# A change to a kernel

A Trainium2 kernel in raw Bass. Each change is traced through the code before it is run; then its result is given, and at the end why.

## The inputs

From the reference program:

~~~python
kernel_name = 'mk_gnn_resnorm_d4_gnn_r8_4827f5'
~~~

The reference program's inputs, by name, type and shape:

~~~text
x: float32 [1250, 768]
src: int32 [20000]
dst: int32 [20000]
edge_type_34: int32 [20000]
edge_weight1: float32 [20000, 1]
L0_gnn_W_ah: float32 [768, 768]
L0_gnn_b_ah: float32 [768]
L0_gnn_W0: float32 [768, 768]
L0_gnn_a_src0: float32 [4, 192]
L0_gnn_a_dst0: float32 [4, 192]
L0_gnn_b0: float32 [768]
L0_gnn_W1: float32 [768, 768]
L0_gnn_a_src1: float32 [4, 192]
L0_gnn_a_dst1: float32 [4, 192]
L0_gnn_b1: float32 [768]
L0_gnn_W2: float32 [768, 768]
L0_gnn_a_src2: float32 [4, 192]
L0_gnn_a_dst2: float32 [4, 192]
L0_gnn_b2: float32 [768]
L0_gnn_W_out: float32 [2304, 768]
L0_gnn_b_out: float32 [768]
L1_gnn_W: float32 [768, 768]
L1_gnn_b: float32 [768]
L2_gnn_W: float32 [64, 64]
L2_gnn_attn_l: float32 [1, 12, 64]
L2_gnn_attn_r: float32 [1, 12, 64]
L2_gnn_W_res: float32 [64, 64]
L3_gnn_W_rel: float32 [34, 768, 768]
L3_gnn_W_root: float32 [768, 768]
L3_gnn_b_rgcn: float32 [768]
L3_gnn_W_gcn: float32 [768, 768]
L3_gnn_b_gcn: float32 [768]
~~~

## The kernel

This version passes the check below. Parts that the changes do not touch are left out, as marked.

~~~python
from contextlib import ExitStack, contextmanager
import concourse.bass as bass
from concourse import mybir
F32 = mybir.dt.float32
F32R = mybir.dt.float32r
BF16 = mybir.dt.bfloat16
I32 = mybir.dt.int32
U16 = mybir.dt.uint16
ALU = mybir.AluOpType
ACT = mybir.ActivationFunctionType
AX = mybir.AxisListType.X
P = 128
N = 1250
NT = (N + P - 1) // P
NP = NT * P
D = 768
KC = D // P
HALF = D // 2
E = 20000
EP, ET = 125, 160
R = 34
RT = (E + R * (P - 1)) // P + 1
GT = 4
BG = (E + NT * (GT * P - 1)) // (GT * P)
BT = BG * GT
CW = NP + R
REC = 4
NONE = -1.0e30
# ... lines 29 to 31 left out
WORK = 5 * KC * D
WAYS = 8
class Steps:
    def __init__(self, eng, sem, carrier=None):
        self.eng, self.sem, self.base, self.k, self.carrier = eng, sem, 0, 0, carrier
# ... lines 37 to 40 left out
    def count(self, ins):
        ins.then_inc(self.sem, 1)
        self.k += 1
# ... lines 44 to 48 left out
    def loop(self, times, per):
        start = self.base + self.k
        with self.eng.Fori(0, times) as i:
            self.base, self.k = start + i * per, 0
            yield i
            assert self.k == per, (self.k, per)
        self.base, self.k = start + times * per, 0
def build(nc, a, out):
    ctx = ExitStack()
    with ctx:
        def sb(name, shape, dt=F32):
            return ctx.enter_context(nc.sbuf_tensor(name, shape, dt))
        def sem(name):
            return ctx.enter_context(nc.semaphore(name))
# ... lines 63 to 70 left out
        agg2_d = dram("agg2_d", (NP, D))
# ... lines 72 to 76 left out
        inv_d = dram("inv_d", (NP * R, 1))
        lrow_d = dram("lrow_d", (24 * NT, P))
        shift_d = dram("shift_d", (12, 3, NP), BF16)
        cnt = sb("cnt", [P, NT * NP], U16)
        ct = sb("ct", [P, NT * CW], U16)
        ident = sb("ident", [P, P])
        ones = sb("ones", [P, P])
# ... lines 84 to 90 left out
        dinv = sb("dinv", [P, NT])
# ... lines 92 to 94 left out
        with nc.sbuf_tensor("mask1", [P, NT * NP], BF16) as mask1, nc.sbuf_tensor("work", [P, WORK], F32) as work, \
             nc.sbuf_tensor("hbuf", [P, NT * (D + 12)], F32) as hbuf:
            pass
        with nc.sbuf_tensor("xsplit7", [P, 8 * D], F32R) as xsplit7:
# ... lines 99 to 104 left out
        ps = ctx.enter_context(nc.psum_tensor("ps", [P, 8, 512], F32))
        psf = ps[:, :, :].rearrange("p b n -> p (b n)")
        cnt3 = cnt[:, :].rearrange("p (j n) -> p j n", j=NT)
        mask1v = mask1[:, :].rearrange("p (j n) -> p j n", j=NT)
        ct3 = ct[:, :].rearrange("p (j n) -> p j n", j=NT)
        mask2v = ct[:, :].bitcast(BF16).rearrange("p (j n) -> p j n", j=NT)
        drec3 = drec[:, :].rearrange("p (k c) -> p k c", c=REC)
        class Carve:
            def __init__(self, region, size):
                self.region, self.size, self.at = region, size, 0
# ... lines 115 to 126 left out
        def meet(eng):
            meetings[eng] = meetings.get(eng, 0) + 1
            eng.drain().then_inc(met, 1)
            eng.wait_ge(met, 5 * meetings[eng])
# ... lines 131 to 135 left out
        class Dense:
            def __init__(self, name, rows, weights, w_at, rows_at, xt_at, bias=None, bias_at=None, beside=None, split=None, single=False, pieces=1):
                self.split = split
                self.single, self.pieces = single, pieces
                self.beside = beside
                self.rows, self.w, self.K = rows, weights, len(rows)
                self.w_at, self.rows_at, self.xt_at = w_at, rows_at, xt_at
                self.bias, self.bias_at = bias, bias_at
                self.pick = f"w_in{dense_counts['stages'] % 2}"
                dense_counts["stages"] += 1
                self.w_in, self.rows_in = dense_sems[self.pick], dense_sems["rows_in"]
                self.turned = dense_sems["turned"]
                self.taken = dense_sems["taken"]
                self.product = dense_sems["product"]
                self.emptied = dense_sems["emptied"]
                K, nw = self.K, 16 * (self.K * pieces + (bias is not None))
                self.b = dict(dense_counts)
                for key, more in ((self.pick, nw), ("rows_in", 16 * K * (NT // 2)), ("turned", K * (NT + 2)), ("taken", K * NT),
                                  ("product", NT + 2), ("emptied", NT + 2)):
                    dense_counts[key] += more
                self.all_turned = dense_counts["turned"]
                self.all_products = dense_counts["product"]
# ... lines 158 to 185 left out
            def multiply(self, pe):
# ... lines 187 to 192 left out
                def turn(i, u, r):
# ... lines 194 to 196 left out
                    if K > 1 and q >= 2:
                        pe.wait_ge(self.taken, self.b["taken"] + 2 * K * i + q - 1)
# ... lines 199 to 201 left out
                    last.then_inc(self.turned, 1)
                def times(i, u):
                    j = 2 * i + u
                    pe.wait_ge(self.taken, self.b["taken"] + K * (j + 1))
                    pe.wait_ge(self.emptied, self.b["emptied"] + j + 1)
# ... lines 207 to 240 left out
            def multiply_single(self, pe, between):
                pe.wait_ge(self.turned, self.b["turned"] + 0)
                pe.wait_ge(self.product, self.b["product"])
                pe.sem_inc(self.turned, 2)
                pe.sem_inc(self.product, 2)
                def turn(j):
# ... lines 247 to 250 left out
                    last.then_inc(self.turned, 1)
                def times(j):
                    pe.wait_ge(self.emptied, self.b["emptied"] + j + 2)
# ... lines 254 to 263 left out
                for j in range(NT):
                    pe.wait_ge(self.taken, self.b["taken"] + j + 1)
# ... lines 266 to 269 left out
            def take(self, act, i, u, col=None, step=None):
                K, j = self.K, 2 * i + u
                act.wait_ge(self.product, self.b["product"] + j + 1)
                for r in range(K):
                    q = K * u + r
                    act.wait_ge(self.turned, self.b["turned"] + 2 * K + 2 * K * i + q + 1)
# ... lines 276 to 288 left out
                    ins.then_inc(self.taken, 1)
# ... lines 290 to 296 left out
            def low_rows(self, v, i, u):
                _, _, xhi, xlo, (_, s_x), n = self.split
                v.wait_ge(self.taken, self.b["taken"] + 2 * i + u + 1)
# ... lines 300 to 318 left out
        class Norm:
            used = 0
            def __init__(self):
                self.var, self.root = norm_var, norm_root
                self.b = NT * Norm.used
                Norm.used += 1
            def vector(self, v, step, z, j):
# ... lines 326 to 331 left out
                v.tensor_scalar(small[:, 14:15], mv[:, 1:2], EPS_LN, None, ALU.add).then_inc(self.var, 1)
# ... lines 333 to 335 left out
            def scalar(self, act, j):
                act.wait_ge(self.var, self.b + j + 1)
                act.activation(small[:, 15:16], small[:, 14:15], ACT.Sqrt).then_inc(self.root, 1)
# ... lines 339 to 370 left out
        s_h = [sem(f"h_out{u}") for u in range(2)]
        s_recs = sem("records_in")
        W_AH = Dense("ah", [a["x"]], [a["L0_gnn_W_ah"]], w_slots[0], rows1, xt1, a["L0_gnn_b_ah"], brow1, single=True)
        W_H = [Dense(f"h{l}", [xa_d], [a[f"L0_gnn_W{l}"]], w_slots[(l + 1) % 2], rows1, xt1, single=(l == 2)) for l in range(3)]
# ... lines 375 to 382 left out
        s_vecs, s_hready, s_hread = sem("attention_vectors_in"), sem("h_tile_ready"), sem("h_tile_read")
        def sp_phase1(sp):
# ... lines 385 to 399 left out
            for l in range(3):
                if l:
                    sp.wait_ge(W_AH.product, (W_AH if l == 1 else W_H[0]).all_products)
                    W_H[l].load(sp)
                sp.wait_ge(W_AH.turned, (W_AH if l == 0 else W_H[l - 1]).all_turned)
                W_H[l].stream(sp)
        def act_phase1(act, step):
            act.sem_inc(W_AH.emptied, 2)
            for u in range(2):
                act.sem_inc(s_x1[u], 16)
                act.sem_inc(s_h[u], 16)
            def empty_x1(j, u, i):
# ... lines 412 to 414 left out
                act.sem_inc(W_AH.emptied, 1)
                act.dma_start(xa_d[bass.ds(j * P, P), :], outs1[:, u, 0:D]).then_inc(s_x1[u], 16)
# ... lines 417 to 423 left out
            for l in range(3):
                act.sem_inc(W_H[l].emptied, 2)
                def empty_h(j, u, i):
                    act.wait_ge(W_H[l].product, W_H[l].b["product"] + j + 3)
                    act.wait_ge(s_h[u], 16 * (i + 1) + 16 * l * (NT // 2))
                    act.wait_ge(s_hread, NT * l + j + 1)
# ... lines 430 to 433 left out
                    act.sem_inc(W_H[l].emptied, 1)
                    act.sem_inc(s_hready, 1)
                    act.dma_start(h_d[l][bass.ds(j * P, P), :], outs1[:, u, :]).then_inc(s_h[u], 16)
                W_H[l].take_and_empty(act, step.loop, 4, empty_h)
        WITH_TILE = 2
        def pe_phase1(pe):
            pe.wait_ge(s_const, 2)
            def offsets(j):
                if j == 1:
                    pe.wait_ge(s_rowsum, 1)
                    pe.matmul(ps[:, 4, HALF:HALF + R + NT], tri[0:EP, :], small[0:EP, 0:R + NT], start=True, stop=True)
                    pe.matmul(ps[:, 5, HALF:HALF + R + NT], ones[0:EP, :], small[0:EP, 0:R + NT], start=True, stop=True).then_inc(s_offs, 1)
            W_AH.multiply_single(pe, offsets)
            pe.wait_ge(s_offtaken, 1)
            for s in W_H[0:2]:
                s.multiply(pe)
            pe.sem_inc(s_ctp, 2)
            def counts(j):
# ... lines 452 to 462 stand in the diff
            src, dst, typ = (edges[:, k, :] for k in range(3))
            step(v.tensor_scalar(ibuf[:, 0, :], dst, 7, None, ALU.arith_shift_right))
# ... lines 465 to 519 left out
            v.sem_inc(s_hread, 2)
            def projected(l, j, u):
                v.wait_ge(s_hready, NT * l + j + 1)
                project(v, step, outs1[:, u, :].rearrange("p (h c) -> p h c", h=4)[:, :, 0:192], avecs[l], prod1, lr0[l], j, 4)
                v.sem_inc(s_hread, 1)
# ... lines 525 to 528 left out
            v.sem_inc(s_cta, 2)
            v.wait_ge(s_recs, 16)
            dve_compare(v, 0, 0)
            for j in range(NT):
                for k in range(WITH_TILE * j, WITH_TILE * (j + 1)):
                    dve_compare(v, k + 1, (k + 1) % 2)
                    dve_add(v, step, k)
                    if k == WITH_TILE * j:
                        projected(2, j, j % 2)
            k0 = WITH_TILE * NT
            pairs = (BG - 1 - k0) // 2
# ... lines 540 to 550 stand in the diff
            step(g.memset(ident[:, :], 0.0))
            step(g.affine_select(out=ident[:, :], in_=ident[:, :], compare_op=ALU.not_equal, fill=1.0,
                                 base=0, pattern=[[-1, P]], channel_multiplier=1))
            step(g.affine_select(out=tri[:, :], in_=ones[:, :], compare_op=ALU.is_gt, fill=0.0,
                                 base=0, pattern=[[1, P]], channel_multiplier=-1))
            step(g.iota(iota[:, :], [[1, NP]], base=0, channel_multiplier=0))
# ... lines 557 to 567 left out
            g.dma_start(drec[:, :], dstrec_d.rearrange("(p k) c -> p (k c)", p=P)).then_inc(s_recs, 16)
            scatter(g, 0)
            step(g.memset(relrec[:, 2 * RT:], 0))
            g.dma_start(relrec[:, 0:2 * RT], relrec_d.rearrange("(p k) c -> p (k c)", p=P)).then_inc(s_recs, 16)
            g.wait_ge(s_recs, 32)
        def scatter(g, which):
            before = 0 if which == 1 else 16 * (ET // WAYS)
            for t in range(ET):
                w = t % WAYS
                if before or t >= WAYS:
                    g.wait_ge(s_scat[w], before + 16 * (t // WAYS))
# ... lines 579 to 581 left out
            for w in range(WAYS):
                g.wait_ge(s_scat[w], before + 16 * (ET // WAYS))
        c2 = Carve(hbuf, NT * (D + 12))
        oh_t = c2(2 * GT * P, BF16).rearrange("p (u n) -> p u n", u=2 * GT)
        oh_s = c2(2 * GT * CW, BF16).rearrange("p (u n) -> p u n", u=2 * GT)
# ... lines 587 to 593 stand in the diff
                    group(2 * i + u, u)
            if BG % 2:
                group(BG - 1, 0)
        def dve_compare(v, k, u):
            v.wait_ge(s_ctp, k + 1)
            slots = slice(GT * u, GT * (u + 1))
            dr = drec3[:, bass.ds(GT * k, GT), :]
            v.tensor_tensor(oh_t[:, slots, :], iota[:, 0:P].unsqueeze(1).to_broadcast([P, GT, P]),
                            dr[:, :, 1].unsqueeze(2).to_broadcast([P, GT, P]), ALU.is_equal)
            v.tensor_tensor(oh_s[:, slots, NP:CW], iota[:, 0:R].unsqueeze(1).to_broadcast([P, GT, R]),
                            dr[:, :, 2].unsqueeze(2).to_broadcast([P, GT, R]), ALU.is_equal)
# ... lines 605 to 628 stand in the diff
        s_crow = sem("count_rows")
        s_row, s_rused, s_cout = sem("plain_rows"), sem("plain_rows_used"), sem("counts_copied")
        s_cturn = sem("counts_turned")
        s_inv = sem("inverse_counts")
        s_invd = sem("inverse_counts_stored")
        s_deg = sem("degrees")
        s_root = sem("degree_roots")
        def dve_phase3(v, step):
# ... lines 637 to 670 stand in the diff
                act.wait_ge(s_rused, j + 1)
# ... lines 672 to 683 stand in the diff
                    turned(2 * i + u, u)
# ... lines 685 to 694 stand in the diff
            last.then_inc(att_sems[0][0], 1)
        def act_lr_rows(act, n, lrt):
            act.wait_ge(att_sems[0][0], n)
            act.activation(lrt[0:12 * NT, :], ps[0:12 * NT, 7, 0:2 * P], ACT.Copy).then_inc(att_sems[0][1], 1)
# ... lines 699 to 703 left out
        att_sems = ([sem(f"att_{n}") for n in ("columns_turned", "columns_copied", "rows_stored")],
                    *([sem(f"att_{n}{u}") for u in range(k)] for n, k in (("l_row_in", 2), ("r_row_in", 2), ("shift_row_in", 2),
                                                                         ("features_in", 3), ("head_stored", 2))),
# ... lines 707 to 716 stand in the diff
                self.b0 = 6 if self.narrow else 3
                self.tpb = NT // self.banks
                cv = Carve(work, WORK)
                self.Lb = [cv(N) for _ in range(2)]
                self.Rb = [cv(N)]
                self.lrt = cv(2 * P)
                self.Rb.append(cv(N))
                self.p = [cv(NP) for _ in range(3)]
                self.junk = cv(N)
                self.o = [cv(NT * C) for _ in range(2)]
                if self.narrow:
                    self.flat = cv(NP)[0:C + 1, :]
                    self.feat = lambda h, s: ft[:, s, h * (C + 1):(h + 1) * (C + 1)]
                else:
                    h5 = Carve(hbuf, NT * (D + 12))
                    self.slots = [h5(NT * (C + 1)).rearrange("p (j c) -> p j c", j=NT) for _ in range(3)]
                    self.feat = lambda h, s: self.slots[h % 3][:, s, :]
                self.l2, self.r4 = cv(24 * NT), cv(24 * NT)
                self.mh = [cv(NT) for _ in range(2)]
# ... lines 736 to 741 stand in the diff
                H, T = self.H, NT * self.H
                self.at = {"l_row": 8 * H, "r_row": 8 * H, "shift_row": 8 * H, "stored": 8 * H, "cols": 1, "max": T, "c": H, "c_out": 16 * H,
                           "relu": 3 * T, "add": 3 * T, "exp": 3 * T, "p": T, "agg": T, "free": 5 * H, "out": H}
                if not self.narrow:
                    self.at = {n: 0 for n in self.at}
                (self.rows, self.s_L, self.s_R, self.s_c_in, self.s_feat, self.s_stored, self.s_cols, self.s_max, self.s_c, self.s_c_out,
                 self.s_relu, self.s_add, self.s_exp, self.s_p, self.s_agg, self.s_free, self.s_out, self.s_flat, self.s_back,
# ... lines 749 to 755 stand in the diff
                        sp.wait_ge(self.s_max, self.at["max"] + NT * (h - 1))
                    sp.dma_start(self.Lb[h % 2], self.row(self.columns[h][0])).then_inc(self.s_L[h % 2], 16)
                def r_row(h):
                    if h >= 2:
                        sp.wait_ge(self.s_relu, self.at["relu"] + 3 * NT * (h - 1))
                    sp.dma_start(self.Rb[h % 2], self.row(self.columns[h][1])).then_inc(self.s_R[h % 2], 16)
                def features(h):
                    if self.narrow:
                        return
                    if h >= 3:
# ... lines 766 to 771 stand in the diff
                                 allow_slow_non_contiguous=True).then_inc(self.s_c_out, 16)
                    sp.wait_ge(self.s_c_out, self.at["c_out"] + 16 * (h + 1))
                    if h >= 2:
# ... lines 775 to 785 stand in the diff
                    if h + 3 < H:
                        l_row(h + 3)
                    if h + 1 < H:
                        r_row(h + 1)
                    if h + 2 < H:
                        features(h + 2)
                        shift(h + 2)
            def pool(self, g, beside=lambda h: None):
                C = self.C
                for h in range(self.H):
                    beside(h)
                    g.wait_ge(self.s_out, self.at["out"] + h + 1)
                    dram, h0 = self.outs[h]
                    g.dma_start(dram.rearrange("(j p) n -> p j n", p=P)[:, :, h0 * C:(h0 + 1) * C],
# ... lines 800 to 806 stand in the diff
                        return
                    h, j = divmod(t, NT)
                    if j == 0:
                        v.wait_ge(self.s_L[h % 2], self.at["l_row"] + 16 * (h // 2 + 1))
                    if t:
                        v.wait_ge(self.s_max, self.at["max"] + t)
                    step.carry()
                    v.tensor_tensor_reduce(self.junk, self.mask[:, j, 0:N], self.Lb[h % 2], 1.0, NONE, ALU.add, ALU.max,
                                           self.mh[h % 2][:, j:j + 1]).then_inc(self.s_max, 1)
                    if j == NT - 1:
                        shifts(h)
                def shifts(h):
# ... lines 819 to 826 left out
                    if h >= 2:
                        v.wait_ge(self.s_c_out, self.at["c_out"] + 16 * (h - 1))
# ... lines 829 to 832 left out
                    v.tensor_tensor(b[2], self.d, b[1], ALU.subtract).then_inc(self.s_c, 1)
                def weigh(q):
                    p = self.p[q % 3]
                    v.wait_ge(self.s_exp, self.at["exp"] + 3 * (q + 1))
                    v.scalar_tensor_tensor(p[:, 0:N], p[:, 0:N], 1.0, cnt3[:, q % NT, 0:N], ALU.min, ALU.mult).then_inc(self.s_p, 1)
                def evict(h):
# ... lines 839 to 849 left out
                    for b in range(self.banks):
                        ins = v.tensor_tensor(o[:, b], acc[:, b, :, 0:C], den[:, b].unsqueeze(2).to_broadcast([P, self.tpb, C]), ALU.mult)
                        ins.then_inc(self.s_free, 1)
                    v.wait_ge(self.s_free, self.at["free"] + self.banks * (h + 1))
                    v.sem_inc(self.s_out, 1)
                step.count(v.tensor_scalar(self.l2, lr[:, 0:24 * NT], SLOPE, None, ALU.mult))
# ... lines 856 to 869 stand in the diff
            def pe(self, pe):
                H, C = self.H, self.C
                def add(q):
# ... lines 873 to 875 left out
                    def piece(b, c0, c1):
                        if s == 0 and b == 0:
                            pe.wait_ge(self.s_c_in[h % 2], self.at["shift_row"] + 16 * (h // 2 + 1))
# ... lines 879 to 891 left out
                def total(q):
# ... lines 893 to 898 left out
                    if self.narrow:
                        for k, n0 in enumerate(range(0, NP, 512)):
                            n1 = min(NP, n0 + 512)
# ... lines 902 to 910 left out
                    for dt in range(NT):
# ... lines 912 to 914 left out
                        last = pe.matmul(ps[:, self.b0 + b, t * (C + 1):(t + 1) * (C + 1)], p[:, dt * P:(dt + 1) * P], self.feat(h, s),
                                         start=(s == 0 and t == 0), stop=(s == NT - 1), skip_group_check=True)
                        if dt == NT - 1:
# ... lines 918 to 927 stand in the diff
                for q in range(NT * H):
# ... lines 929 to 934 stand in the diff
                    if q >= NT * H:
                        return
                    h, s = divmod(q, NT)
                    c0, c1 = self.CUTS[b]
                    if s == 0 and b == 0:
                        act.wait_ge(self.s_R[h % 2], self.at["r_row"] + 16 * (h // 2 + 1))
# ... lines 941 to 943 left out
                    act.activation(ps[:, b, 0:c1 - c0], self.Rb[h % 2][:, c0:c1], ACT.Relu, bias=lr[:, col:col + 1]).then_inc(self.s_relu, 1)
                def exponent(q, b):
# ... lines 946 to 950 left out
                    act.wait_ge(self.s_add, self.at["add"] + 3 * q + b + 1)
                    act.activation(self.p[q % 3][:, c0:c1], ps[:, b, 0:c1 - c0], ACT.Exp, bias=self.l2[:, col:col + 1], scale=1.0 - SLOPE)\
                       .then_inc(self.s_exp, 1)
                def sums_out(h):
# ... lines 955 to 957 left out
                    for k, n0 in enumerate(range(0, NP, 512)):
                        n1 = min(NP, n0 + 512)
                        act.activation(self.flat[:, n0:n1], ps[0:self.C + 1, 3 + k, 0:n1 - n0], ACT.Copy).then_inc(self.s_flat, 1)
                act.wait_ge(self.s_primed, 6 if self.narrow else 3)
# ... lines 962 to 967 stand in the diff
                    relu(q + 1, 0)
                    exponent(q, 2)
                    relu(q + 1, 1)
                    relu(q + 1, 2)
                    if self.narrow and q >= NT and q % NT == 1:
# ... lines 973 to 979 stand in the diff
        def gather_inverses(g, first, last):
            for k in range(first, last):
                g.indirect_dma_start(out=invs[:, k:k + 1], out_offset=None, in_=inv_d,
                                     in_offset=bass.IndirectOffsetOnAxis(relrec[:, 2 * k + 1:2 * k + 2], 0)).then_inc(s_invs, 16)
        def store_tiles(g, step, ready, slots, dst, stored, before=0):
            def store(j, u):
                g.wait_ge(ready, before + j + 1)
                step.carry()
                n = tile_rows(j) if dst is out else P
                g.dma_start(dst[bass.ds(j * P, n), :], slots[0:n, u, :]).then_inc(stored[u], 16)
# ... lines 990 to 994 left out
            for u in range(2):
                g.wait_ge(stored[u], 8 * before + 16 * (NT // 2))
# ... lines 997 to 1047 left out
        def dve_wout(v, step):
            def split(l, c):
# ... lines 1050 to 1053 left out
                step(v.tensor_tensor(wsplit[:, at + KC * D:at + KC * D + D], w, wsplit[:, at:at + D].bitcast(F32), ALU.subtract))
                if c == KC - 1:
# ... lines 1056 to 1061 stand in the diff
                for j in range(2):
# ... lines 1063 to 1068 stand in the diff
                        split(l + 1, c)
                    if l == 0:
                        v.wait_ge(s_b4, 16 * NT)
                    v.wait_ge(d.product, d.b["product"] + j + 3)
                    step(v.tensor_tensor(halves(z), d.psum(j % 2), halves(z), ALU.add))
                    v.sem_inc(d.emptied, 1)
# ... lines 1075 to 1088 left out
        conv_sems = {n: sem("conv_" + n) for n in ("b_in", "g", "cols", "agg", "emptied", "ready", "w_split", "x_low", "g_high", "cols_low")}
        conv_sems.update(x_in=two("conv_x_in"), stored=two("conv_stored"))
        class Convolution:
            def __init__(self, turn, rows, weight, bias, x_dram, out_dram):
                self.bias, self.out_dram, self.n = bias, out_dram, turn
                whi, wlo, glo = (wsplit[:, 0:KC * D], wsplit[:, KC * D:2 * KC * D], wsplit[:, 2 * KC * D:2 * KC * D + NT * D])
                xhi, xlo = (xsplit[:, k * 2 * D:(k + 1) * 2 * D].rearrange("p (u n) -> p u n", u=2) for k in range(2))
                xp, wp = Carve(xplain[:, :], NT * NP // 2 - 4 * D), Carve(wplain[:, :], KC * D)
                self.dense = Dense("conv", [rows], [weight], work[:, 3 * KC * D:4 * KC * D].rearrange("p (c n) -> p c n", c=KC),
                                   xp(2 * D).rearrange("p (u r n) -> p u r n", u=2, r=1),
                                   xp(2 * D).rearrange("p (u c n) -> p u c n", u=2, c=KC),
                                   split=(whi, wlo, xhi, xlo, (conv_sems["w_split"], conv_sems["x_low"]), turn))
                self.col, self.col_lo = ([wsplit[:, (2 * k + u) * NP:(2 * k + u + 1) * NP].rearrange("p (s n) -> p s n", s=NT)
                                          for u in range(2)] for k in range(2))
                self.g, self.g_lo = hsplit[:, 0:NT * D], glo
                self.brow = wp(D)
                self.xs = wp(2 * D).rearrange("p (u n) -> p u n", u=2)
                self.z = wp(2 * D).rearrange("p (u n) -> p u n", u=2)
                self.s_ghi, self.s_collo = conv_sems["g_high"], conv_sems["cols_low"]
                self.x_dram = x_dram
                self.x_in, self.stored = conv_sems["x_in"], conv_sems["stored"]
                self.s_b_in, self.s_g, self.s_cols, self.s_ready = (conv_sems[n] for n in ("b_in", "g", "cols", "ready"))
                self.s_agg, self.s_emptied = conv_sems["agg"], conv_sems["emptied"]
                self.at = turn * NT
                self.at2 = turn * (NT + 2)
                self.norm = Norm()
            def sp(self, sp):
                self.dense.stream(sp)
                sp.dma_start(self.brow, self.bias.partition_broadcast(P)).then_inc(self.s_b_in, 16)
                with sp.Fori(0, NT // 2) as i:
                    for u in range(2):
                        j = 2 * i + u
                        sp.wait_ge(self.s_emptied, self.at2 + j + 1)
                        sp.dma_start(self.xs[:, u, :], self.x_dram[bass.ds(j * P, P), :]).then_inc(self.x_in[u], 16)
            def act(self, act, step):
# ... lines 1124 to 1129 left out
                def column(j, u):
                    act.wait_ge(self.s_agg, self.at2 + j + 1)
                    act.activation(self.col[u], cnt3[:, :, bass.ds(j * P, P)], ACT.Copy).then_inc(self.s_cols, 1)
# ... lines 1133 to 1156 left out
            def dve(self, v, step):
                v.sem_inc(self.dense.emptied, 2)
# ... lines 1159 to 1161 left out
                def low_g(j, u):
# ... lines 1163 to 1165 left out
                    v.sem_inc(d.emptied, 1)
# ... lines 1167 to 1175 left out
                def low_column(j, u):
                    v.wait_ge(self.s_cols, self.at + j + 1)
# ... lines 1178 to 1221 left out
        def sp_heads(sp):
# ... lines 1223 to 1228 left out
            with sp.Fori(0, NT // 2) as i:
                for u in range(2):
                    j = 2 * i + u
                    sp.wait_ge(s_turn5, j + 1)
                    sp.dma_start(rows5[:, u, :], x2_d[bass.ds(j * P, P), :]).then_inc(s_rows5[u], 16)
# ... lines 1234 to 1260 left out
        def act_heads(act, step):
# ... lines 1262 to 1264 left out
            with step.loop(NT // 2, 4) as i:
# ... lines 1266 to 1271 left out
                for u in range(2):
                    j = 2 * i + u
                    act.wait_ge(s_res5[u], 16 * (i + 1))
                    for hf in range(2):
                        act.wait_ge(s_prod5, 2 * j + hf + 3)
                        for b, n in ((0, 2), (1, 1)):
                            blocks = ps[:, 4 + 2 * hf + b, 0:n * 2 * P].rearrange("p (c k m) -> p c k m", k=2, m=P)
                            head = 6 * hf + 4 * b
                            act.activation(hbuf[:, bass.ds(j * (D + 12) + head * 65, 65 * 2 * n)].rearrange("p (c h m) -> p c h m", h=2, m=65)[:, :, :, 0:64],
                                           blocks[:, :, 0, :].rearrange("p c (h m) -> p c h m", h=2), ACT.Copy)
                            ins = act.activation(res5[:, u, head * 64:head * 64 + n * P].rearrange("p (c m) -> p c m", m=P),
                                                 blocks[:, :, 1, :], ACT.Copy)
                        step(ins)
                        act.sem_inc(s_free5, 1)
# ... lines 1286 to 1292 stand in the diff
                step.count(v.tensor_tensor(blk, blk, ident[:, :], op))
            step.wait()
# ... lines 1295 to 1299 left out
        def sp_join(sp):
            W_ROOT.load(sp)
            def parts(j, u, i):
                if not isinstance(i, int) or i:
                    sp.wait_ge(s_st6[u], 16 * i)
                for t, src in zip(in6, (agg2_d, res_d, x2_d)):
                    sp.dma_start(t[:, u, :], src[bass.ds(j * P, P), :]).then_inc(s_in6[u], 16)
# ... lines 1307 to 1347 left out
        def dve_rel(v, step):
            v.sem_inc(s_split7, 1)
            with step.loop(R // 2, 2 * KC) as i:
                for u in range(2):
# ... lines 1352 to 1355 left out
                    for c in range(KC):
# ... lines 1357 to 1359 left out
                        ins = v.tensor_tensor(wlo7[:, at:at + D], w, whi7[:, at:at + D].bitcast(F32), ALU.subtract)
                    ins.then_inc(s_split7, 1)
        def pool_rel(g, step):
# ... lines 1363 to 1371 left out
            g.wait_ge(W_ROOT.turned, W_ROOT.all_turned)
# ... lines 1373 to 1380 left out
        def pe_rel(pe):
# ... lines 1382 to 1384 left out
            def turn(u, gathers, k):
# ... lines 1386 to 1415 left out
        def act_rel(act, step):
# ... lines 1417 to 1419 left out
            def empty(j, u, i):
                act.wait_ge(W_ROOT.product, W_ROOT.b["product"] + j + 3)
                step(act.activation(halves(hbuf[:, bass.ds(j * D, D)]), W_ROOT.psum(u), ACT.Copy))
                act.sem_inc(W_ROOT.emptied, 1)
# ... lines 1424 to 1436 left out
            def store(k, u, stores):
# ... lines 1438 to 1442 left out
                act.dma_start(msg_d[bass.ds(k * P, P), :], msg7[:, u % 2, :]).then_inc(s_msgst[u % 2], 16)
# ... lines 1444 to 1482 left out
        def pe_sum(pe):
            def group(k, u, gathers):
# ... lines 1485 to 1487 left out
                pe.wait_ge(s_g8[u], 16 * GT * gathers)
# ... lines 1489 to 1500 left out
        def dve_sum(v, step):
            v.tensor_copy(rows8, drec3[:, :, 3]).then_inc(s_idx8, 1)
            def select(k, u):
                if not isinstance(k, int) or k >= 2:
                    v.wait_ge(s_sum8, k - 1)
                v.tensor_tensor(sel8[:, GT * u:GT * (u + 1), :], iota[:, 0:P].unsqueeze(1).to_broadcast([P, GT, P]),
                                drec3[:, bass.ds(GT * k, GT), 1].unsqueeze(2).to_broadcast([P, GT, P]), ALU.is_equal).then_inc(s_sel8, 1)
            def add(k, u):
# ... lines 1509 to 1529 left out
        block = ctx.enter_context(nc.Block())
        @block.sync
# ... lines 1532 to 1542 stand in the diff
            sp_wout(sp)
            meet(sp)
            conv1.sp(sp)
# ... lines 1546 to 1559 left out
            meet(sp)
        @block.tensor
# ... lines 1562 to 1568 stand in the diff
                d.multiply(pe)
            meet(pe)
            conv1.pe(pe)
            meet(pe)
# ... lines 1573 to 1578 stand in the diff
            meet(pe)
            pe_sum(pe)
# ... lines 1581 to 1584 left out
        @block.scalar
        def _(act):
# ... lines 1587 to 1593 stand in the diff
            meet(act)
            conv1.act(act, step)
# ... lines 1596 to 1598 left out
            act_lr_rows(act, 2, att2.lrt)
# ... lines 1600 to 1607 left out
        @block.vector
        def _(v):
# ... lines 1610 to 1617 stand in the diff
            conv1.dve(v, step)
            meet(v)
# ... lines 1620 to 1622 left out
            att2.dve(v, step)
            meet(v)
            self_loops(v, step, ALU.add)
            v.sem_inc(W_ROOT.emptied, 2)
# ... lines 1627 to 1633 left out
            meet(v)
        @block.gpsimd
# ... lines 1636 to 1642 stand in the diff
            pool_wout(g, step)
            meet(g)
# ... lines 1645 to 1678 left out
~~~

## The check

Each version is built for the chip and then run in the instruction-level simulator with its race detector on. The run must end, and the outputs must be finite and agree with the reference within bounds. A version can fail by a data race, a semaphore race, a deadlock, NaN or inf, wrong values, a read of memory that it has not written, or a refusal by the build. The simulator fills memory that was never written with NaN and refuses most reads of bytes that still belong to an earlier tile.

## Change 1, to the kernel above

~~~diff
--- before.py
+++ after.py
@@ -452,11 +452,16 @@
                 for k in range(WITH_TILE * j, WITH_TILE * (j + 1)):
                     pe_group(pe, k, k % 2)
             W_H[2].multiply_single(pe, counts)
-            with pe.Fori(0, (BG - WITH_TILE * NT) // 2) as i:
-                for u in range(2):
-                    pe_group(pe, 2 * i + WITH_TILE * NT + u, u)
-            for k in range(BG - (BG - WITH_TILE * NT) % 2, BG):
-                pe_group(pe, k, k % 2)
+            first = WITH_TILE * NT
+            pe_group(pe, first, 0)
+            pe.wait_ge(s_hread, 2 + 3 * NT)
+            pe_lr_rows(pe, 1)
+            pe.wait_ge(W_H[2].emptied, W_H[2].b["emptied"] + NT + 2)
+            with pe.Fori(0, (BG - 1 - first) // 2) as i:
+                for u in (1, 0):
+                    pe_group(pe, 2 * i + first + 2 - u, u, alternate=True)
+            for k in range(BG - (BG - 1 - first) % 2, BG):
+                pe_group(pe, k, k % 2, alternate=True)
         def dve_phase1(v, step):
             v.wait_ge(s_edges, 48)
             v.wait_ge(s_const, 2)
@@ -540,11 +545,11 @@
             with step.loop(pairs, 2) as i:
                 for u in range(2):
                     dve_compare(v, 2 * i + k0 + u + 1, 1 - u)
-                    dve_add(v, step, 2 * i + k0 + u)
+                    dve_add(v, step, 2 * i + k0 + u, u)
             for k in range(k0 + 2 * pairs, BG):
                 if k + 1 < BG:
                     dve_compare(v, k + 1, (k + 1) % 2)
-                dve_add(v, step, k)
+                dve_add(v, step, k, k % 2)
         def pool_phase1(g, step):
             step(g.memset(ones[:, :], 1.0))
             g.sem_inc(s_const, 1)
@@ -587,7 +592,7 @@
         s_oh = sem("onehots")
         s_ctp = sem("count_products")
         s_cta = sem("counts_added")
-        counted = psf[:, 4 * 512:4 * 512 + CW]
+        counted = [psf[:, b * 512:b * 512 + CW] for b in (4, 0)]
         def group_loop(fori, group):
             with fori(BG // 2) as i:
                 for u in range(2):
@@ -605,24 +610,27 @@
             for w in range(GT):
                 one = drec3[:, bass.ds(GT * k + w, 1), :].rearrange("p k c -> p (k c)")
                 v.tensor_scalar(oh_s[:, GT * u + w, 0:NP], iota[:, :], one[:, 0:1], None, ALU.is_equal).then_inc(s_oh, 1)
-        def dve_add(v, step, k):
+        def dve_add(v, step, k, u=0):
             if isinstance(k, int) and k == 0:
                 v.wait_ge(s_tables, 1)
             b = v.value_load(group_dst[0:1, bass.ds(k, 1)], min_val=0, max_val=NT - 1)
             v.wait_ge(s_ctp, k + 3)
             c = ct[:, bass.ds(b * CW, CW)]
-            step(v.tensor_tensor(c, counted, c, ALU.add))
+            step(v.tensor_tensor(c, counted[u], c, ALU.add))
             v.sem_inc(s_cta, 1)
-        def pe_group(pe, k, u):
-            pe.wait_ge(s_cta, k + 2)
+        def pe_group(pe, k, u, alternate=False):
+            pe.wait_ge(s_cta, k + (1 if alternate else 2))
+            sums = counted[u if alternate else 0]
             for w in range(GT):
                 pe.wait_ge(s_oh, GT * k + w + 1)
                 for n0 in range(0, CW, 512):
                     n1 = min(n0 + 512, CW)
-                    last = pe.matmul(counted[:, n0:n1], oh_t[:, GT * u + w, :], oh_s[:, GT * u + w, n0:n1],
+                    last = pe.matmul(sums[:, n0:n1], oh_t[:, GT * u + w, :], oh_s[:, GT * u + w, n0:n1],
                                      start=(w == 0), stop=(w == GT - 1))
             last.then_inc(s_ctp, 1)
         c3 = Carve(work, WORK)
+        c3(4 * KC * D)
+        turned_ps = [psf[:, 3 * 512 + u * NP:3 * 512 + (u + 1) * NP] for u in range(2)]
         crow = c3(2 * NP).rearrange("p (u n) -> p u n", u=2)
         deg = c3(NT)
         inv = c3(NT * R).rearrange("p (j r) -> p j r", j=NT)
@@ -637,34 +645,36 @@
             step(v.tensor_scalar(inv, ct3[:, :, NP:CW], 1.0, None, ALU.max))
             step(v.reciprocal(inv, inv))
             v.sem_inc(s_inv, 1)
+            step(v.tensor_reduce(deg, ct3[:, :, NP:CW], AX, ALU.add))
+            step(v.tensor_scalar(deg, deg, 1.0, None, ALU.add))
+            v.sem_inc(s_deg, 1)
             v.sem_inc(s_rused, 2)
-            with step.loop(NT // 2, 8) as i:
-                for u in range(2):
-                    j = 2 * i + u
-                    row, c = crow[:, u, :], ct[:, bass.ds(j * CW, NP)]
-                    v.wait_ge(s_row, j + 1)
-                    dg = crow[:, u, bass.ds(j * P, P)]
-                    step(v.tensor_tensor(dg, dg, ident[:, :], ALU.add))
-                    v.sem_inc(s_crow, 1)
-                    step.count(v.tensor_scalar(mask1[:, bass.ds(j * NP, NP)], row, 0.0, NONE, ALU.is_equal, ALU.mult))
-                    step.count(v.tensor_scalar(ct[:, bass.ds(j * CW, NP)].bitcast(BF16), c, 0.0, NONE, ALU.is_equal, ALU.mult))
-                    step(v.tensor_reduce(deg[:, bass.ds(j, 1)], row, AX, ALU.add))
-                    v.sem_inc(s_rused, 1)
-            v.sem_inc(s_deg, 1)
-            v.wait_ge(s_root, 1)
-            step(v.reciprocal(dinv[:, :], dinv[:, :]))
+        def dve_mask(v, step, j):
+            row = crow[:, j % 2, :]
+            v.wait_ge(s_row, j + 1)
+            dg = row[:, j * P:(j + 1) * P]
+            step(v.tensor_tensor(dg, dg, ident[:, :], ALU.add))
+            v.sem_inc(s_crow, 1)
+            step(v.tensor_scalar(mask1[:, j * NP:(j + 1) * NP], row, 0.0, NONE, ALU.is_equal, ALU.mult))
+            v.sem_inc(s_rused, 1)
+        def dve_mask2(v, step, j):
+            c = ct[:, j * CW:j * CW + NP]
+            step.count(v.tensor_scalar(c.bitcast(BF16), c, 0.0, NONE, ALU.is_equal, ALU.mult))
         def pe_phase3(pe):
             pe.sem_inc(s_cturn, 2)
-            pe.wait_ge(s_hread, 2 + 3 * NT)
-            pe_lr_rows(pe, 1)
+            pe.wait_ge(s_cta, 2 + BG)
+            att0.prime(pe)
             with pe.Fori(0, NT // 2) as i:
                 for u in range(2):
                     j = 2 * i + u
                     pe.wait_ge(s_crow, j + 1)
                     pe.wait_ge(s_cout, j + 1)
-                    for s in range(NT):
-                        last = pe.transpose(psf[:, u * 2048 + s * P:u * 2048 + (s + 1) * P], crow[:, u, s * P:(s + 1) * P], ident[:, :])
+                    for k, s in enumerate((0, 1, 2, 3, 4, 5, 6, 7, 8, 9) if u == 0 else (2, 3, 4, 5, 6, 7, 8, 9, 0, 1)):
+                        if k == 8:
+                            pe.wait_ge(s_cout, j + 2)
+                        last = pe.transpose(turned_ps[u][:, s * P:(s + 1) * P], crow[:, u, s * P:(s + 1) * P], ident[:, :])
                     last.then_inc(s_cturn, 1)
+            pe.wait_ge(s_cout, 2 + NT)
         def act_phase3(act):
             def row(j, u):
                 act.wait_ge(s_cturn, j + 1)
@@ -672,12 +682,14 @@
                 act.activation(crow[:, u, :], ct[:, bass.ds(j * CW, NP)], ACT.Copy).then_inc(s_row, 1)
             def turned(j, u):
                 act.wait_ge(s_cturn, j + 3)
-                act.activation(cnt3[:, :, bass.ds(j * P, P)], psf[:, u * 2048:u * 2048 + NP].rearrange("p (s n) -> p s n", n=P), ACT.Copy)\
+                act.activation(cnt3[:, :, bass.ds(j * P, P)], turned_ps[u].rearrange("p (s n) -> p s n", n=P), ACT.Copy)\
                    .then_inc(s_cout, 1)
             act.sem_inc(s_cout, 2)
             act_lr_rows(act, 1, att0.lrt)
             act.wait_ge(s_cta, 2 + BG)
             row(0, 0)
+            act.wait_ge(s_deg, 1)
+            act.activation(dinv[:, :], deg, ACT.Sqrt).then_inc(s_root, 1)
             with act.Fori(0, NT // 2 - 1) as i:
                 for u in range(2):
                     row(2 * i + u + 1, 1 - u)
@@ -685,10 +697,6 @@
             row(NT - 1, 1)
             turned(NT - 2, 0)
             turned(NT - 1, 1)
-            act.wait_ge(s_deg, 1)
-            act.activation(dinv[:, :], deg, ACT.Sqrt).then_inc(s_root, 1)
-            for u in range(2):
-                act.wait_ge(s_h[u], 16 * (3 * NT // 2 + 1))
         def pe_lr_rows(pe, n):
             for k in range(2):
                 last = pe.transpose(ps[0:12 * NT, 7, k * P:(k + 1) * P], lr[:, k * 12 * NT:(k + 1) * 12 * NT], ident[:, :])
@@ -707,10 +715,12 @@
                     *(sem(f"att_{n}") for n in (
                         "columns_ready", "maxima_taken", "shift_ready", "shift_stored", "relu_ready", "shift_added", "exp_ready",
                         "weights_ready", "summed", "sums_free", "head_ready", "sums_copied", "turned_back", "banks_primed")))
+        first_turned = [sem("att_first_shift_turned"), sem("att_first_shift_copied")]
         class Attention:
             H, CUTS = 12, [(0, 418), (418, 834), (834, N)]
-            AHEAD = NT
-            def __init__(self, C, mask, columns, outs, isolated):
+            AHEAD = 4
+            def __init__(self, turn, C, mask, columns, outs, isolated):
+                self.turn = turn
                 self.C, self.mask, self.columns, self.outs, self.isolated = C, mask, columns, outs, isolated
                 self.narrow = C < P
                 self.banks = 2 if self.narrow else 5
@@ -736,6 +746,8 @@
                 self.y, self.z, self.M, self.c, self.den = (cv(NT) for _ in range(5))
                 self.d = cv(NT)
                 self.ones3 = cv(P, BF16, 3)
+                self.ident = cv(P, BF16)
+                self.turned = cv(P, BF16, 3 * NT)
                 self.parts = [cv(3 * NT, BF16) for _ in range(2)]
                 self.crow = [cv(NP, BF16, 3) for _ in range(2)]
                 self.used = cv.at
@@ -749,7 +761,7 @@
                  self.s_primed) = att_sems
             def row(self, v):
                 return lrow_d[v:v + NT, :].rearrange("j p -> (j p)")[0:N].partition_broadcast(P)
-            def sp(self, sp):
+            def sp(self, sp, before=lambda: None):
                 H = self.H
                 def l_row(h):
                     if h >= 2:
@@ -766,6 +778,11 @@
                         sp.wait_ge(self.s_agg, self.at["agg"] + NT * (h - 2))
                     sp.dma_start(self.slots[h % 3], h_d[h // 4].rearrange("(j p) n -> p j n", p=P)[:, :, (h % 4) * 193:(h % 4 + 1) * 193])\
                       .then_inc(self.s_feat[h % 3], 16)
+                def first_shift():
+                    sp.wait_ge(first_turned[1], self.turn)
+                    sp.dma_start(shift_d[0].rearrange("t (j p) -> (t j) p", p=P), self.turned).then_inc(self.s_c_out, 16)
+                    sp.wait_ge(self.s_c_out, self.at["c_out"] + 16)
+                    sp.dma_start(self.crow[0], shift_d[0]).then_inc(self.s_c_in[0], 16)
                 def shift(h):
                     sp.wait_ge(self.s_c, self.at["c"] + h + 1)
                     sp.dma_start(shift_d[h].rearrange("t (j p) -> p t j", p=P), self.parts[h % 2].rearrange("p (t j) -> p t j", t=3),
@@ -775,11 +792,12 @@
                         sp.wait_ge(self.s_add, self.at["add"] + 3 * NT * (h - 1))
                     sp.dma_start(self.crow[h % 2], shift_d[h]).then_inc(self.s_c_in[h % 2], 16)
                 l_row(0)
+                r_row(0)
                 l_row(1)
-                r_row(0)
+                before()
                 features(0)
                 features(1)
-                shift(0)
+                first_shift()
                 l_row(2)
                 shift(1)
                 for h in range(H):
@@ -800,7 +818,7 @@
                                 self.o[h % 2].rearrange("p (j c) -> p j c", j=NT)).then_inc(self.s_stored[h % 2], 16)
                 for u in range(2):
                     g.wait_ge(self.s_stored[u], self.at["stored"] + 16 * (self.H // 2))
-            def dve(self, v, step):
+            def dve(self, v, step, before=lambda j: None):
                 H, C = self.H, self.C
                 def maximum(t):
                     if t >= NT * H:
@@ -856,14 +874,21 @@
                 step.count(v.tensor_scalar(self.r4, lr[:, 0:24 * NT], 0.25, None, ALU.mult))
                 for p in self.p:
                     step.count(v.memset(p[:, N:NP], 0.0))
+                step.count(v.tensor_copy(self.ident, ident[:, :]))
                 step(v.tensor_copy(self.ones3, ones[0:3, :]))
                 v.sem_inc(self.s_cols, 1)
                 for t in range(NT + self.AHEAD):
+                    if t < NT:
+                        before(t)
                     maximum(t)
+                taken = NT + self.AHEAD
                 late = 3 if self.narrow else 0
                 for q in range(NT * H):
                     weigh(q)
-                    maximum(q + NT + self.AHEAD)
+                    upto = min(taken + 2, q + 1 + 2 * NT)
+                    for t in range(taken, upto):
+                        maximum(t)
+                    taken = upto
                     if q >= NT and q % NT == late:
                         evict(q // NT - 1)
                 evict(H - 1)
@@ -918,10 +943,8 @@
                             last.then_inc(self.s_agg, 1)
                         if dt in (1, 4, 7):
                             adds[dt // 3]()
-                pe.wait_ge(self.s_cols, self.at["cols"] + 1)
-                for b in range(3):
-                    pe.matmul(ps[:, b, :], ones[0:1, :], ident[0:1, :].unsqueeze(1).to_broadcast([1, 4, P]), start=True, stop=True)\
-                      .then_inc(self.s_primed, 1)
+                pe.wait_ge(self.s_c, self.at["c"] + 1)
+                pe.transpose(ps[0:3 * NT, 7, 448:512].bitcast(BF16), self.parts[0], self.ident).then_inc(first_turned[0], 1)
                 for q in range(2):
                     for piece in add(q):
                         piece()
@@ -929,6 +952,10 @@
                     total(q)
                 if self.narrow:
                     turn_back(H - 1)
+            def prime(self, pe):
+                for b in range(3):
+                    pe.matmul(ps[:, b, :], ones[0:1, :], ident[0:1, :].unsqueeze(1).to_broadcast([1, 4, P]), start=True, stop=True)\
+                      .then_inc(self.s_primed, 1)
             def act(self, act):
                 H = self.H
                 def relu(q, b):
@@ -962,6 +989,8 @@
                 act.wait_ge(self.s_cols, self.at["cols"] + 1)
                 for b in range(3):
                     relu(0, b)
+                act.wait_ge(first_turned[0], self.turn)
+                act.activation(self.turned, ps[0:3 * NT, 7, 448:512].bitcast(BF16), ACT.Copy).then_inc(first_turned[1], 1)
                 for q in range(NT * H):
                     exponent(q, 0)
                     exponent(q, 1)
@@ -973,7 +1002,7 @@
                         sums_out(q // NT - 1)
                 if self.narrow:
                     sums_out(H - 1)
-        att0 = Attention(D // 4, mask1v, [((2 * l * 4 + h) * NT, ((2 * l + 1) * 4 + h) * NT) for l in range(3) for h in range(4)],
+        att0 = Attention(1, D // 4, mask1v, [((2 * l * 4 + h) * NT, ((2 * l + 1) * 4 + h) * NT) for l in range(3) for h in range(4)],
                          [(gat_d[l], h) for l in range(3) for h in range(4)], False)
         assert att0.used <= WORK - KC * D
         s_invs = sem("inverse_counts_gathered")
@@ -1056,6 +1085,8 @@
                     v.sem_inc(s_split4, 1)
             for c in range(KC):
                 split(0, c)
+            v.wait_ge(s_root, 1)
+            step(v.reciprocal(dinv[:, :], dinv[:, :]))
             for l in range(3):
                 d = W_OUT[l]
                 v.sem_inc(d.emptied, 2)
@@ -1063,6 +1094,8 @@
                     d.low_rows(v, j // 2, j % 2)
                 for j in range(NT):
                     z = z4[:, j, :]
+                    if l == 2:
+                        dve_mask2(v, step, j)
                     if l == 1 and j == 6:
                         v.wait_ge(W_OUT[0].product, W_OUT[0].all_products)
                     for c in {6: (0, 1), 7: (2, 3), 8: (4,), 9: (5,)}.get(j, ()) if l < 2 else ():
@@ -1286,7 +1319,7 @@
                     act.dma_start(res_d[bass.ds(j * P, P), :], res5[:, u, :]).then_inc(s_res5[u], 16)
             for u in range(2):
                 act.wait_ge(s_res5[u], 16 * (NT // 2 + 1))
-        att2 = Attention(D // 12, mask2v, [(h * NT, (12 + h) * NT) for h in range(12)], [(agg2_d, h) for h in range(12)], True)
+        att2 = Attention(2, D // 12, mask2v, [(h * NT, (12 + h) * NT) for h in range(12)], [(agg2_d, h) for h in range(12)], True)
         def self_loops(v, step, op):
             for j in range(NT):
                 blk = cnt3[:, j, j * P:(j + 1) * P]
@@ -1532,11 +1565,14 @@
         def _(sp):
             sp_phase1(sp)
             sp_lr_rows(sp, 1, att0.lrt)
-            sp.wait_ge(s_inv, 1)
-            sp.dma_start(inv_d.rearrange("(j p r) c -> p j (r c)", p=P, r=R), inv).then_inc(s_invd, 16)
+            def counts_stored():
+                sp.wait_ge(s_inv, 1)
+                sp.dma_start(inv_d.rearrange("(j p r) c -> p j (r c)", p=P, r=R), inv).then_inc(s_invd, 16)
+                sp.wait_ge(s_cta, 2 + BG)
+                for u in range(2):
+                    sp.wait_ge(s_h[u], 16 * (3 * NT // 2 + 1))
+            att0.sp(sp, counts_stored)
             sp.wait_ge(s_invd, 16)
-            meet(sp)
-            att0.sp(sp)
             for c in range(KC):
                 W_OUT[0].load_piece(sp, c)
             meet(sp)
@@ -1562,7 +1598,6 @@
         def _(pe):
             pe_phase1(pe)
             pe_phase3(pe)
-            meet(pe)
             att0.pe(pe)
             meet(pe)
             for d in W_OUT:
@@ -1573,6 +1608,7 @@
             pe_heads(pe)
             meet(pe)
             pe_lr_rows(pe, 2)
+            att2.prime(pe)
             att2.pe(pe)
             meet(pe)
             pe_rel(pe)
@@ -1587,7 +1623,6 @@
             step = Steps(act, act_step)
             act_phase1(act, step)
             act_phase3(act)
-            meet(act)
             att0.act(act)
             meet(act)
             act_wout(act, step)
@@ -1610,8 +1645,10 @@
             step = Steps(v, dve_step, dve_carrier)
             dve_phase1(v, step)
             dve_phase3(v, step)
-            meet(v)
-            att0.dve(v, step)
+            v.wait_ge(s_recs, 32)
+            for u in range(2):
+                v.wait_ge(s_h[u], 16 * (3 * NT // 2 + 1))
+            att0.dve(v, step, lambda j: dve_mask(v, step, j))
             meet(v)
             dve_wout(v, step)
             meet(v)
@@ -1636,7 +1673,7 @@
         def _(g):
             step = Steps(g, pool_step, pool_carrier)
             pool_phase1(g, step)
-            meet(g)
+            g.wait_ge(s_invd, 16)
             att0.pool(g, lambda h: gather_inverses(g, 16 * h, min(RT, 16 * (h + 1))))
             g.wait_ge(s_invs, 16 * RT)
             meet(g)
~~~

### Trace

1. Hunks in order.
 - pe_phase1 tail: group 20, then lr rows (bank 7), then alternating groups.
 - DVE tail: `dve_add` gains `u`.
 - `counted` becomes two areas, banks 4-6 and 0-2.
 - `c3` moves 4*KC*D words up; `turned_ps` starts at bank 3.
 - dve_phase3: `deg` comes from the relation columns; masks become `dve_mask` and `dve_mask2`.
 - pe_phase3: primes banks 0-2; new transpose order.
 - act_phase3: `turned_ps`, Sqrt moved, `s_h` waits gone.
 - Attention: `turn`, AHEAD=4, `ident`, `turned`, `first_shift`, maximum pacing, PE transpose into bank 7, `prime`.
 - dve_wout: dinv reciprocal and `dve_mask2`.
 - Main: one `meet` removed on all five engines; new waits on SP, DVE and Pool.

2. Group counts. BG = (20000+10*511)//512 = 49, first = 20, pairs = (49-1-20)//2 = 14. PE: group 20 uses `counted[0]`. The loop gives k = 21 (u=1), 22 (u=0), up to 2*13+22 = 48 (u=0); the tail is range(49,49). DVE: add 20 u=0, 21 u=1, up to 47, then 48 with `k % 2` = 0. Both sides pick the same area.

3. Can PE overwrite an area before its add? Group 20 waits `s_cta` 22, so adds 0-19 are done. Group 21 waits 22, and area 1 is free. Group 22 waits 23, so add 20 is done; group 48 waits 49, so add 46 is done. Add k waits `s_ctp` k+3, after group k. One-hot slots: compare K waits K+1, meaning group K-2 is done. The areas have disjoint banks, so PE and DVE never share one.

4. Are banks 0-2 free of W_H[2] by group 21? `pe.wait_ge(W_H[2].emptied, ...+NT+2)` waits for all ten empties. The wait on `s_hread` 32 needs projected(2,9), which DVE runs before adding group 19 and without group 20. Compare 20 needs only group 18. No cycle arises.

5. Phase 3 banks. `turned_ps[0]` is words 1536-2815: banks 3, 4 and half of 5. `turned_ps[1]` is 2816-4095: the other half of 5, then 6 and 7. Bank 5 is shared. For u=0, tiles s=8,9 lie there and come at k=8; for u=1 tiles 0,1 come last, also k=8. There PE waits `s_cout` j+2, so turned(j-1) has been copied. The entry wait j+1 gives turned(j-2). j=0 passes on the initial 2; j=1 waits 3, so turned(0) is done; j=9 waits 11. turned(j) needs row(j+1), which needs masks through j-1, never turned(j) itself. The shared bank stays ordered without a cycle.

6. Bank 7 is also read by `act_lr_rows`. PE first writes there at j=1, after `s_crow` 2, which follows row(1) on Act, queued behind that read. The PSUM page of the Trainium skill calls the ScalarE queue strict FIFO, and row(1)'s increment comes at its completion. Ordered.

7. Prime. `s_cta` 2+BG precedes it, so DVE no longer reads banks 0-2. Later transposes use banks 3-7, so nothing clears the bits that prime sets. For att2, prime follows a meet and lr rows in bank 7. Act waits `s_primed` 3, then 6.

8. `deg`: the relation columns per destination sum to the in-degree, and +1 is the self loop that the row sum had included through ident. Values match. Act waits `s_deg` before Sqrt; DVE waits `s_root` before the reciprocal in dve_wout, ahead of the convolutions.

9. Masks. `before(t)` writes mask t before maximum(t) reads it; its `step` calls precede. mask2 is written in place in ct at l == 2 for j = 0..9, long after row copies and before att2.

10. First shift. `self.parts[0]` is [128,30] bf16, the identity is bf16, the output [30,128] bf16 in words 448-511 of bank 7: 256 bytes, unit step, even count. The PSUM page says such a transpose clears the bank's bits and lands properly in aligned pairs. Totals in bank 7 use 2*193 = 386 columns (att2: the transposes of `turn_back`, 5*65 = 325), below 448, and begin with start afterwards: add(0) waits for shift_row, which waits for Act's copy through `first_turned[1]`. The earlier turned(9) read ends before `pe.wait_ge(s_cout, 2 + NT)`.
 For att2, `s_c` at 13 follows L rows, hence the stored lr copy.

11. DMA layout: partition t*NT+j against "t (j p) -> (t j) p" agree. `s_c_out` receives 16 for head 0, then shift(1) waits 32; twelve increments per attention keep `at`. shifts(2) waits 16 before rewriting parts[0], which PE read earlier in that chain.

12. Pacing. taken = 14; q=0 gives 16, q=2 gives 20, q=5 gives min(26,26), then q+21 as before. shifts(1) runs at q=2, after weigh(2), which needs only head 0's row, features 0 and R row 0, all issued before SP blocks in shift(1). t=29 comes at q=9; r_row(1) is issued before shift(2) blocks, so relu(10,0) gets its row. The last t=119 is reached. No deadlock.

13. Space. `att0.used`: 5256 through Rb, +3840+1250+3840 = 14186, +480+20+50+10 = 14746, +192+30+1280 = 16248, against 18432. `c3` beyond 18432 takes about 2910 of 4608. Disjoint from attention. W_OUT[0] pieces load after att0.sp and `s_invd`.

14. The removed meet. Pool waits `s_invd` before gathers. SP's features wait for `s_cta` 51 and `s_h` 256, covering the one-hots in hbuf (5768 words against slots 0 and 1 at 3860) and h_d. DVE waits `s_recs` 32 and `s_h`. SP writes Lb and Rb[0] into work words 0-3750 before those waits, and Act and DVE write crow and inv at 18432 up, also before `s_h`. Which phase 1 buffers lie there (outs1, rows1, record staging) is in lines left out. The printed order is at least consistent: lrt at 3750 was already written at this point. cnt3 for `weigh` is ordered through `s_cout` to PE, then `s_add` and `s_exp`.

15. Weighing. Every printed chain closes: counts, banks, shift row, pacing. The riskiest new access is the bank 5 sharing, closed by `pe.wait_ge(s_cout, j + 2)`. What remains is a possible race in work, where early writes might meet the h stores or staging; the lines shown give no proof of it. The forecast is a pass, with a data race as the main alternative.

Verdict before the run: it passes the check (chance of passing: 70 in 100).

### Result

The version passed the check. It also gave the right result on a Trainium2 chip.

## Why change 1 passed

A near version failed with a data race:

~~~text
PsumBankConflict: PSUM bank conflict (core 0): PE WRITE(ps) and the earlier Activation READ(ps) both use PSUM bank 7, partitions 0-31, and nothing orders them: the earlier instruction is Activation instruction #174 and engine PE is only synchronized with Activation instructions through #173.
Prior Instruction I-8964 : ACT Activation wait:S[counts_turned]>=12 out=[dt.uint16@cnt_set+1152:[[12800, 128], [1280, 10], [1, 128]]] in=[dt.float32@ps_set+2816:[[4096, 128], [1, 1280]], 0, 1, 0] func=ActivationFunctionType.Copy  update:S[counts_copied]++1
[cut]
~~~

From that version to this one:

~~~diff
--- before.py
+++ after.py
@@ -675,4 +675,5 @@
                         last = pe.transpose(turned_ps[u][:, s * P:(s + 1) * P], crow[:, u, s * P:(s + 1) * P], ident[:, :])
                     last.then_inc(s_cturn, 1)
+            pe.wait_ge(s_cout, 2 + NT)
         def act_phase3(act):
             def row(j, u):
~~~

The removed meeting used to stand between the count transposes and the attention. Now PE's next write into bank 7 is `pe.transpose(ps[0:3 * NT, 7, 448:512].bitcast(BF16), ...)`. Act's last `turned` read covers words 2816 to 4095, so it ends in that bank.

At j = 9 PE's last wait inside the loop, `pe.wait_ge(s_cout, j + 2)`, needs 11. Two initial increments plus nine copies meet it, so it proves only turned(0) to turned(8). The later wait on `s_c` does not add turned(9): it follows the masks, hence row(9), which Act issues before turned(8) and turned(9). The closing line is `pe.wait_ge(s_cout, 2 + NT)`, 12, which includes turned(9).

The near version lacks that one line. Its message shows the Act read with `counts_turned>=12` at `ps_set+2816`, which is j + 3 for j = 9. PE is known only through #173, likely turned(8). The part of the message shown does not name the PE instruction. It is likely the shift transpose, whose 30 output partitions fit partitions 0-31.

The rule is in the message and the PSUM page: two engines in one bank and quadrant need an order, even at different addresses. The page says the chip does not arbitrate. The near version on a chip: not run.

The trace in hindsight. The forecast was right. Step 10 decided it: it places the new transpose in bank 7 and quotes `pe.wait_ge(s_cout, 2 + NT)` as the end of turned(9). Step 5's counts agree: j + 2 reaches only turned(j-1), so 11 at j = 9 leaves turned(9) open. Step 15 ranked the bank 5 sharing highest; the near run shows the bank 7 handoff after the loop breaking once its wait is gone. Step 14 left the early writes into `work` open because the phase 1 buffer layout is in left-out lines; the simulator run reported no race there, and the chip run gave the right result. Step 13's total also assumes that the left-out `Carve` adds no padding.

To carry over. When a meeting between phases is removed, check that each engine's first write into a PSUM bank waits for the other engine's last read of that bank, since a pipelined loop's own waits may stop one trip short.
